# A change to a kernel

A Trainium2 kernel in Tile for eight cores. Each change is traced through the code before it is run; then its result is given, and at the end why.

## The inputs

From the reference program:

~~~python
kernel_name = 'mk_conv_attn_hybrid_d2_conv_nchw256_7828d5'
~~~

The reference program's inputs, by name, type and shape, before any split over the cores:

~~~text
x: bfloat16 [8, 256, 32, 32]
L0_conv_w_qkv: bfloat16 [256, 1536]
L0_conv_b_qkv: bfloat16 [1536]
L0_conv_w_out: bfloat16 [512, 256]
L0_conv_b_out: bfloat16 [256]
L1_attn_W: bfloat16 [256, 256]
L1_ffn_router_w: bfloat16 [8, 256]
L1_ffn_w1: bfloat16 [8, 256, 256]
L1_ffn_b1: bfloat16 [8, 256]
L1_ffn_w2: bfloat16 [8, 256, 256]
L1_ffn_b2: bfloat16 [8, 256]
~~~

## The kernel

This version passes the check below. Parts that the changes do not touch are left out, as marked.

~~~python
import concourse.bass as bass
import concourse.tile as tile
from concourse import mybir
from concourse.libnrt import PhysicalAddress, get_dma_mask_from_physical, logical_to_physical_core_id
F32 = mybir.dt.float32
BF16 = mybir.dt.bfloat16
ACTF = mybir.ActivationFunctionType
ALU = mybir.AluOpType
AX = mybir.AxisListType
GROUPS = [list(range(8))]
def input_shard_spec():
    return {"x": (("core_a", "core_b", "hbm"), None, None, None)}
def make_ident(nc, t):
    nc.gpsimd.memset(t, 0.0)
    nc.gpsimd.affine_select(
        out=t, in_=t, compare_op=ALU.not_equal, fill=1.0, base=0,
        pattern=[[-1, 128]], channel_multiplier=1,
    )
def kernel(tc, ins, outs):
    nc = tc.nc
    out = outs[0]
    x = ins["x"]
    w_qkv, b_qkv = ins["L0_conv_w_qkv"], ins["L0_conv_b_qkv"]
    w_out, b_out = ins["L0_conv_w_out"], ins["L0_conv_b_out"]
    W = ins["L1_attn_W"]
    rw, w1, b1, w2, b2 = (ins["L1_ffn_" + n] for n in ("router_w", "w1", "b1", "w2", "b2"))
    H = 8
    PE, ACT, DVE, POOL = (mybir.EngineType.PE, mybir.EngineType.Activation, mybir.EngineType.DVE, mybir.EngineType.Pool)
    with tc.tile_pool(name="const", bufs=1) as cp, \
         tc.tile_pool(name="ps", bufs=1, space=bass.MemoryType.PSUM) as pp:
        def big(n, dt=F32):
            return pp.tile([128, 4096 // (4 if dt == F32 else 2)], dt, name=n, tag="big", bufs=3)
        def mm(n, dt=F32):
            return pp.tile([128, 2048 // (4 if dt == F32 else 2)], dt, name=n, tag="mm", bufs=2)
        xT = cp.tile([128, 2, 1024], BF16, name="xT")
        wq = cp.tile([128, 2, 1536], BF16, name="wq")
        bq_st = cp.tile([128, 2, 64], BF16, name="bq_st")
        wz = cp.tile([128, 512], BF16, name="wz")
# ... lines 39 to 50 left out
        ident = cp.tile([128, 128], BF16, name="ident")
        make_ident(nc, ident[:])
        bv = cp.tile([128, 8, 64], BF16, name="bv")
        nc.gpsimd.dma_start(out=bv[:], in_=b_qkv.rearrange("(h t d) -> h t d", h=8, t=3)[:, 2, :].partition_broadcast(128))
        bo = cp.tile([128, 256], BF16, name="bo")
        nc.gpsimd.dma_start(out=bo[:], in_=b_out[:].partition_broadcast(128))
        wo = cp.tile([128, 8, 256], BF16, name="wo")
# ... lines 58 to 60 left out
        Wt = cp.tile([128, 2, 256], BF16, name="Wt")
        nc.sync.dma_start(out=Wt[:], in_=W.rearrange("(k p) d -> p k d", p=128))
        rb_st = cp.tile([128, 2, 256], BF16, name="rb_st")
# ... lines 64 to 66 left out
        b2t = cp.tile([128, 256], BF16, name="b2t")
        nc.gpsimd.memset(b2t[:], 0.0)
        nc.sync.dma_start(out=b2t[0:8, :], in_=b2[:])
        w1t = cp.tile([128, 8, 2, 256], BF16, name="w1t")
        w2t = cp.tile([128, 8, 2, 256], BF16, name="w2t")
# ... lines 72 to 74 left out
        neghalf = cp.tile([128, 8], F32, name="neghalf")
        nc.gpsimd.memset(neghalf[:], -0.5)
        rev = cp.tile([128, 4, 8], F32, name="rev")
        for e in range(8):
            nc.gpsimd.memset(rev[:, :, e:e + 1], float(8 - e))
        bqT = cp.tile([128, 24], F32, name="bqT")
        rbT = cp.tile([128, 2, 2, 8], BF16, name="rbT")
        b1T = cp.tile([128, 2, 8], F32, name="b1T")
        ones = cp.tile([128, 128], F32, name="ones")
        nc.gpsimd.memset(ones[:], 1.0)
        half = cp.tile([128, 1], F32, name="half")
        nc.gpsimd.memset(half[:], 0.5)
        ibo = cp.tile([128, 128], BF16, name="ibo")
        nc.gpsimd.memset(ibo[:], 1.0 / 128)
        cw = [cp.tile([128, 4, 128], BF16, name=f"cw{g}") for g in range(2)]
        for g in range(2):
            nc.gpsimd.memset(cw[g][:], 0.0)
        PIECES = [(0, 512, (0, 1)), (512, 256, (0, 1)), (768, 256, (0,)), (768, 256, (1,))]
        every = []
        for i, (_, ln, ds) in enumerate(PIECES):
            ev = cp.tile([128, 7, len(ds), ln], BF16, name=f"every{i}")
            nc.gpsimd.memset(ev[:], 0.0)
            every.append(ev)
        q_sb = cp.tile([128, 8, 512], BF16, name="q_sb")
        k_sb = cp.tile([128, 8, 1024], BF16, name="k_sb")
        v_sb = cp.tile([128, 8, 512], BF16, name="v_sb")
        resT = cp.tile([128, 8, 512], BF16, name="resT")
        Z = cp.tile([128, 9, 8], F32, name="Z")
        shift = cp.tile([128, 1], F32, name="shift")
        sched = tc.manual_schedule(engines={PE, ACT, DVE, POOL})
        sched.__enter__()
        def proj_q(h, on_act=False):
            ps = mm("psq")
            for kc in range(2):
# ... lines 109 to 115 left out
        def proj_k(h, hf):
            ps = mm("psk")
            for kc in range(2):
                for dup in range(2):
                    nc.tensor.matmul(ps[dup * 64:dup * 64 + 64, :], lhsT=wq5[:, kc, h, 1, :],
                                     rhs=xT[:, kc, hf * 512:hf * 512 + 512], start=kc == 0, stop=kc == 1)
            nc.vector.tensor_scalar(out=k_sb[:, h, hf * 512:hf * 512 + 512], in0=ps[:], scalar1=bqT[:, 3 * h + 1:3 * h + 2], scalar2=None, op0=ALU.add)
        def proj_v(jt):
            ps = mm("psv")
            for kc in range(2):
                nc.tensor.matmul(ps[:], lhsT=xT[:, kc, jt * 128:jt * 128 + 128], rhs=wq5[:, kc, :, 2, :], start=kc == 0, stop=kc == 1)
            nc.vector.tensor_tensor(out=v_sb[:, jt, :], in0=ps[:], in1=bv[:].rearrange("p h d -> p (h d)"), op=ALU.add)
        osum = {}
        def obank(c):
            t = osum[c // 2]
            o = (c % 2) * 256
            return (t[:, o:o + 256], t[:, 512 + o:512 + o + 256])
        def opre(p):
            t = osum[p] = big("osum")
            for hf in range(2):
                nc.tensor.matmul(t[:, hf * 512:hf * 512 + 512], lhsT=ibo[:], rhs=bo[:].unsqueeze(1).to_broadcast([128, 2, 256]), start=True, stop=False, skip_group_check=True)
            for c in (2 * p, 2 * p + 1):
                for hf in range(2):
                    nt = hf * 4 + c
                    for kc in range(2):
                        nc.tensor.matmul(obank(c)[hf][:, kc * 128:kc * 128 + 128], lhsT=xT[:, kc, nt * 128:nt * 128 + 128], rhs=ident[:], start=False, stop=False, skip_group_check=True)
        def oheads(p, hs):
            for c in (2 * p, 2 * p + 1):
                for h in hs:
                    for hf in range(2):
                        nc.tensor.matmul(obank(c)[hf], lhsT=resT[hf * 64:hf * 64 + 64, h, c * 128:c * 128 + 128], rhs=wo[hf * 64:hf * 64 + 64, h, :],
                                         start=False, stop=h == H - 1, skip_group_check=True)
        with tc.tile_pool(name="P", bufs=2) as Pp, tc.tile_pool(name="sm", bufs=2) as sp:
# ... lines 149 to 155 left out
            zjunk = sp.tile([128, 512], BF16, name="zjunk", bufs=1)
            by_dve = lambda h, jt: 1 <= h <= 6 and jt in (1, 2, 3, 4)
            def qk(s):
                h, jt = divmod(s, 8)
                if jt == 0:
                    Ps[h] = Pp.tile([128, 8, 1024], BF16, name="P")
                ps = sct[s] = big("pss")
                for hf in range(2):
                    nc.tensor.matmul(ps[:, hf * 512:hf * 512 + 512], lhsT=k_sb[hf * 64:hf * 64 + 64, h, jt * 128:jt * 128 + 128],
                                     rhs=q_sb[hf * 64:hf * 64 + 64, h, :], start=True, stop=True)
            def expo(s):
                h, jt = divmod(s, 8)
                acc = {} if by_dve(h, jt) else dict(accum_out=Z[:, h, jt:jt + 1])
                nc.scalar.activation(out=Ps[h][:, jt, :], in_=sct[s][:], func=ACTF.Exp, scale=0.125, **acc)
            def zsum(s):
                h, jt = divmod(s, 8)
                if by_dve(h, jt):
                    nc.vector.tensor_tensor_reduce(out=zjunk[:], in0=Ps[h][:, jt, 0:512], in1=Ps[h][:, jt, 512:1024], scale=1.0, scalar=0.0,
                                                   op0=ALU.add, op1=ALU.add, accum_out=Z[:, h, jt:jt + 1])
            def pv_scale(h):
                rz = sp.tile([128, 8], F32, name="rz")
                nc.vector.reciprocal(rz[:], Z[:, h, :])
                vs = sp.tile([128, 8, 64], BF16, name="vs")
                nc.vector.tensor_tensor(out=vs[:], in0=v_sb[:, :, h * 64:h * 64 + 64], in1=rz[:].unsqueeze(2).to_broadcast([128, 8, 64]), op=ALU.mult)
                pvs[h] = [vs, None]
            def pv_mm(h, jt, src=None):
                vs = pvs[h][0]
                if jt == 0:
                    pvs[h][1] = mm("pspv")
                acc = pvs[h][1]
                P = src if src is not None else Ps[h]
                for hf in range(2):
                    nc.tensor.matmul(acc[hf * 64:hf * 64 + 64, :], lhsT=vs[:, jt, :], rhs=P[:, jt, hf * 512:hf * 512 + 512],
                                     start=jt == 0, stop=jt == 7)
            def pv_out(h, parts=1):
                n = 512 // parts
                for i in range(parts):
                    nc.vector.tensor_copy(resT[:, h, i * n:i * n + n], pvs[h][1][:, i * n:i * n + n])
            def pv_one(h, jt):
                if jt == 0:
                    pvs[h] = [sp.tile([128, 8, 64], BF16, name="vs"), None]
                vs = pvs[h][0]
                rz = sp.tile([128, 1], F32, name="rz1")
                nc.vector.reciprocal(rz[:], Z[:, h, jt:jt + 1])
                nc.vector.tensor_scalar(out=vs[:, jt, :], in0=v_sb[:, jt, h * 64:h * 64 + 64], scalar1=rz[:], scalar2=None, op0=ALU.mult)
                pv_mm(h, jt)
            def l1_shift():
                sq = sp.tile([128, 512], F32, name="sq", bufs=1)
                wf = Wt[:].rearrange("p k d -> p (k d)")
                nc.gpsimd.tensor_tensor(out=sq[:], in0=wf, in1=wf, op=ALU.mult)
                ssq = sp.tile([128, 1], F32, name="ssq")
                nc.vector.tensor_reduce(out=ssq[:], in_=sq[:], axis=AX.X, op=ALU.add)
                ps = mm("pssq")
                nc.tensor.matmul(ps[:, 0:1], lhsT=ones[:], rhs=ssq[:], start=True, stop=True)
                tot = sp.tile([128, 1], F32, name="tot")
                nc.vector.tensor_copy(tot[:], ps[:, 0:1])
                root = sp.tile([128, 1], F32, name="root")
                nc.gpsimd.tensor_tensor(out=root[:], in0=tot[:], in1=half[:], op=ALU.pow)
                nc.gpsimd.tensor_scalar(out=shift[:], in0=root[:], scalar1=-3.2, scalar2=0.0, op0=ALU.mult, op1=ALU.add)
            def stage_small():
                tp = mm("tps", BF16)
                for i in range(2):
                    for k in range(2):
                        j = i * 2 + k
                        nc.tensor.transpose(tp[:, j * 128:j * 128 + 128], rb_st[:, i, k * 128:k * 128 + 128], ident[:])
                tpv = tp[:, 0:512].rearrange("p (i k e) -> p i k e", i=2, k=2)
                nc.vector.tensor_copy(rbT[:], tpv[:, :, :, 0:8])
                nc.vector.tensor_copy(b1T[:], tpv[:, 1, :, 0:8])
            proj_q(0, on_act=True)
            proj_k(0, 0)
            qk(0)
# ... lines 227 to 229 left out
            VJ = {1: [0], 2: [1], 3: [2, 3], 4: [4], 5: [5], 6: [6], 7: [7]}
            for s in range(64):
# ... lines 232 to 239 left out
                if h == 0:
                    for j in VJ.get(jt, []):
                        proj_v(j)
                if h > 0:
                    if jt == 1:
                        pv_scale(h - 1)
                    if jt == (3 if h < 7 else 2):
                        for j in range(4):
                            pv_mm(h - 1, j)
                    if jt == (5 if h < 7 else 3):
                        for j in range(4, 8):
                            pv_mm(h - 1, j)
                        pv_out(h - 1)
                if h == 3 and jt == 7:
                    l1_shift()
                if h == 4 and jt == 7:
                    stage_small()
                if s >= 2:
                    zsum(s - 2)
                if s + 3 < 64:
                    qk(s + 3)
                if h == 7:
                    if jt == 4:
                        for j in range(4):
                            pv_one(7, j)
                    if jt == 5:
                        pv_one(7, 4)
                    if jt == 6:
                        pv_one(7, 5)
                        opre(0)
                        oheads(0, range(7))
                    if jt == 7:
                        pv_one(7, 6)
                        opre(1)
                        pv_one(7, 7)
                        pv_out(7, parts=2)
                        oheads(0, [7])
                        oheads(1, range(8))
        lp = tc.alloc_tile_pool(name="late", bufs=1, reuse_waits="tile")
        t1 = lp.tile([128, 8, 256], F32, name="t1")
        t2 = t1
        xn = lp.tile([128, 8, 258], BF16, name="xn")
        nc.gpsimd.memset(xn[:, :, 256:258], 1.0)
        xnT = lp.tile([128, 2, 1024], BF16, name="xnT")
        zT = lp.tile([128, 2, 1024], BF16, name="zT")
        PT = lp.tile([128, 8, 1024], BF16, name="PT")
        xn2T = [lp.tile([128, 2, 512], BF16, name=f"xn2T{g}") for g in range(2)]
        u = lp.tile([128, 8, 256], BF16, name="u")
        st1 = lp.tile([128, 8, 2], F32, name="st1")
        rs1 = lp.tile([128, 8], F32, name="rs1")
        nm1 = lp.tile([128, 8], F32, name="nm1")
        st2 = lp.tile([128, 8, 2], F32, name="st2")
        rs2 = lp.tile([128, 8], F32, name="rs2")
        nm2 = lp.tile([128, 8], F32, name="nm2")
        RZ = lp.tile([128, 8], F32, name="RZ")
        ge = [lp.tile([128, 2, 512], BF16, name=f"ge{e}") for e in range(8)]
        cbc = [lp.tile([128, 8, 512], BF16, name=f"cbc{g}") for g in range(2)]
        cT = [lp.tile([128, 512], BF16, name=f"cT{g}") for g in range(2)]
        ob = [lp.tile([128, len(ds), ln], BF16, name=f"ob{i}") for i, (_, ln, ds) in enumerate(PIECES)]
        flag = lp.tile([1, 1], mybir.dt.int32, name="flag")
        with tc.tile_pool(name="wk", bufs=2) as wp, tc.tile_pool(name="sm1", bufs=4) as sp, \
             tc.tile_pool(name="dr", bufs=1, space=bass.MemoryType.DRAM) as dp:
            cd = [dp.tile([8, 512], BF16, name=f"cd{g}") for g in range(2)]
            def stats(src, st, nt):
                b6 = sp.tile([128, 6], F32, name="b6")
                nc.vector.bn_stats(b6[:], src)
                nc.vector.bn_aggr(st[:, nt, :], b6[:])
            def rstd(st, rs, nm, sl, eps):
                ve = sp.tile([128, 2], F32, name="ve")
                nc.gpsimd.tensor_scalar(out=ve[:], in0=st[:, sl, 1], scalar1=eps, scalar2=0.0, op0=ALU.add, op1=ALU.add)
                nc.gpsimd.tensor_tensor(out=rs[:, sl], in0=ve[:], in1=neghalf[:, 0:2], op=ALU.pow)
                ng = sp.tile([128, 2], F32, name="ng")
                nc.gpsimd.tensor_scalar(out=ng[:], in0=st[:, sl, 0], scalar1=-1.0, scalar2=0.0, op0=ALU.mult, op1=ALU.add)
                nc.gpsimd.tensor_tensor(out=nm[:, sl], in0=ng[:], in1=rs[:, sl], op=ALU.mult)
            def norm_a(dst, src, nm, rs, nt):
                nc.scalar.activation(out=dst, in_=src, func=ACTF.Identity, bias=nm[:, nt:nt + 1], scale=rs[:, nt:nt + 1])
            def norm_v(dst, src, st, rs, nt):
                nc.vector.tensor_scalar(out=dst, in0=src, scalar1=st[:, nt, 0:1], scalar2=rs[:, nt:nt + 1], op0=ALU.subtract, op1=ALU.mult)
            def pos(nt):
                return (nt % 4) * 2 + nt // 4
            def nat(j):
                return (j % 2) * 4 + j // 2
            def mid():
                for c in range(4):
                    for hf in range(2):
                        stats(obank(c)[hf], st1, hf * 4 + c)
                    rstd(st1, rs1, nm1, slice(c, 8, 4), 1e-5)
                tpa = big("tpa", BF16)
                def tview(c):
                    o = (c % 2) * 1024 + (c // 2) * 512
                    return tpa[:, o:o + 512]
                def xnorm(c, vec):
                    for hf in range(2):
                        nt = hf * 4 + c
                        if hf in vec:
                            norm_v(xn[:, nt, 0:256], obank(c)[hf], st1, rs1, nt)
                        else:
                            norm_a(xn[:, nt, 0:256], obank(c)[hf], nm1, rs1, nt)
                def trans(c):
                    for hf in range(2):
                        for k in range(2):
                            nc.tensor.transpose(tview(c)[:, (k * 2 + hf) * 128:(k * 2 + hf) * 128 + 128], xn[:, hf * 4 + c, k * 128:k * 128 + 128], ident[:])
                def tevac(c, eng):
                    o, i = xnT[:, :, c * 256:c * 256 + 256], tview(c).rearrange("p (k n) -> p k n", k=2)
                    if eng == "a":
                        nc.scalar.copy(out=o, in_=i)
                    else:
                        nc.vector.tensor_copy(o, i)
                def zproj(c):
                    zp = mm("zp")
                    for d in range(2):
                        for k in range(2):
                            nc.tensor.matmul(zp[:, d * 256:d * 256 + 256], lhsT=Wt[:, k, d * 128:d * 128 + 128], rhs=xnT[:, k, c * 256:c * 256 + 256], start=k == 0 and d == 0, stop=k == 1 and d == 1, skip_group_check=True)
                    nc.scalar.copy(out=zT[:, :, c * 256:c * 256 + 256], in_=zp[:].rearrange("p (d n) -> p d n", d=2))
                xnorm(0, ())
                trans(0)
                tevac(0, "a")
                xnorm(1, (1,))
                trans(1)
                zproj(0)
                tevac(1, "v")
                xnorm(2, (1,))
                trans(2)
                zproj(1)
                tevac(2, "v")
                xnorm(3, (1,))
                trans(3)
                zproj(2)
                tevac(3, "v")
                zproj(3)
                for p in range(2):
                    for hf in range(2):
                        n0 = hf * 4 + 2 * p
                        nc.vector.tensor_copy(t1[:, n0:n0 + 2, :], osum[p][:, hf * 512:hf * 512 + 512].rearrange("p (a n) -> p a n", a=2))
            ys = {}
            def y_mm(nt, js):
                for j in js:
                    nc.tensor.matmul(ys[nt], lhsT=PT[:, j, pos(nt) * 128:pos(nt) * 128 + 128], rhs=xn[:, nat(j), 0:257], start=j == 0, stop=j == 7)
            def y_alloc(which):
                if which == 0:
                    for nt in range(2):
                        ys[nt] = mm("psy")[:, 0:257]
                nts = {0: (2, 3), 1: (4, 5), 2: (6, 7)}[which]
                t = big("psyb")
                for i, nt in enumerate(nts):
                    ys[nt] = t[:, i * 512:i * 512 + 257]
            def l1_fast():
                for j in range(8):
                    S = big("S")
                    for hf in range(2):
                        for k in range(2):
                            nc.tensor.matmul(S[:, hf * 512:hf * 512 + 512], lhsT=zT[:, k, j * 128:j * 128 + 128], rhs=xnT[:, k, hf * 512:hf * 512 + 512], start=k == 0, stop=k == 1)
                    nc.scalar.activation(out=PT[:, j, :], in_=S[:], func=ACTF.Exp, bias=shift[:])
                    if j == 1:
                        y_alloc(0)
                    if j >= 1:
                        for nt in range(4):
                            y_mm(nt, [j - 1])
                y_alloc(1)
                y_mm(4, range(7))
                for nt in range(4):
                    y_mm(nt, [7])
                y_mm(4, [7])
            def l1_out(nt):
                y = ys[nt]
                nc.vector.reciprocal(RZ[:, nt:nt + 1], y[:, 256:257])
                nc.vector.scalar_tensor_tensor(out=t2[:, nt, :], in0=y[:, 0:256], scalar=RZ[:, nt:nt + 1], in1=t1[:, nt, :], op0=ALU.mult, op1=ALU.add)
                stats(t2[:, nt, :], st2, nt)
                if nt % 2 == 1:
                    rstd(st2, rs2, nm2, slice(nt - 1, nt + 1), 1e-5)
            xbs = {}
            def norm2(nt, act):
                xb = xbs[nt] = wp.tile([128, 256], BF16, name="xb", bufs=4)
                if act:
                    norm_a(xb[:], t2[:, nt, :], nm2, rs2, nt)
                else:
                    norm_v(xb[:], t2[:, nt, :], st2, rs2, nt)
                nc.gpsimd.tensor_tensor(out=u[:, nt, :], in0=t2[:, nt, :], in1=xb[:], op=ALU.add)
            def trans2(n0, act):
                g, i0 = n0 // 4, n0 % 4
                tp = mm("tpx2", BF16)
                for i in range(2):
                    for k in range(2):
                        nc.tensor.transpose(tp[:, (k * 2 + i) * 128:(k * 2 + i) * 128 + 128], xbs[n0 + i][:, k * 128:k * 128 + 128], ident[:])
                o, s = xn2T[g][:, :, i0 * 128:i0 * 128 + 256], tp[:, 0:512].rearrange("p (k n) -> p k n", k=2)
                if act:
                    nc.scalar.copy(out=o, in_=s)
                else:
                    nc.vector.tensor_copy(o, s)
            B3 = [128, 4, 8]
            def bc(t):
                return t.unsqueeze(2).to_broadcast(B3)
            rt = {}
            def router_a(g):
                ps = mm("psl")
                for i in range(4):
                    for k in range(2):
                        nc.tensor.matmul(ps[:, i * 8:i * 8 + 8], lhsT=xn2T[g][:, k, i * 128:i * 128 + 128], rhs=rbT[:, 0, k, :], start=(i == 0 and k == 0), stop=(i == 3 and k == 1), skip_group_check=True)
                psv = ps[:, 0:32].rearrange("p (t e) -> p t e", t=4)
                m4 = sp.tile([128, 4], F32, name="m4")
                d = sp.tile(B3, F32, name="d")
                nc.vector.tensor_reduce(out=m4[:], in_=psv, axis=AX.X, op=ALU.max)
                nc.vector.tensor_tensor(out=d[:], in0=psv, in1=bc(m4[:]), op=ALU.subtract)
                rt[g] = d
            def router_b(g):
                d = rt[g]
                th = sp.tile(B3, F32, name="th")
                nc.scalar.activation(out=th[:], in_=d[:], func=ACTF.Tanh, scale=0.5)
                key = sp.tile(B3, F32, name="key")
                nc.vector.scalar_tensor_tensor(out=key[:], in0=rev[:], scalar=2e-6, in1=d[:], op0=ALU.mult, op1=ALU.add)
                v8 = sp.tile(B3, F32, name="v8")
                for i in range(4):
                    nc.vector.max(out=v8[:, i, :], in_=key[:, i, :])
                den = sp.tile(B3, F32, name="den")
                nc.vector.tensor_scalar(out=den[:], in0=th[:], scalar1=-1.0, scalar2=1.0, op0=ALU.mult, op1=ALU.add)
                sel = sp.tile(B3, F32, name="sel")
                nc.vector.tensor_tensor(out=sel[:], in0=key[:], in1=v8[:, :, 1:2].to_broadcast(B3), op=ALU.is_ge)
                nc.vector.reciprocal(den[:], den[:])
                E = sp.tile(B3, F32, name="E")
                nc.vector.scalar_tensor_tensor(out=E[:], in0=th[:], scalar=1.0, in1=den[:], op0=ALU.add, op1=ALU.mult)
                s4 = sp.tile([128, 4], F32, name="s4")
                nc.vector.tensor_tensor(out=sel[:], in0=sel[:], in1=E[:], op=ALU.mult)
                nc.vector.tensor_reduce(out=s4[:], in_=E[:], axis=AX.X, op=ALU.add)
                dn = sp.tile([128, 4], F32, name="dn")
                nc.vector.tensor_reduce(out=dn[:], in_=sel[:], axis=AX.X, op=ALU.add)
                nc.vector.scalar_tensor_tensor(out=dn[:], in0=s4[:], scalar=1e-12, in1=dn[:], op0=ALU.mult, op1=ALU.max)
                nc.vector.reciprocal(dn[:], dn[:])
                nc.vector.tensor_tensor(out=cw[g][:, :, 0:8], in0=sel[:], in1=bc(dn[:]), op=ALU.mult)
            def router_c(g):
                tp = mm("tpc", BF16)
                for i in range(4):
                    nc.tensor.transpose(tp[:, i * 128:i * 128 + 128], cw[g][:, i, :], ident[:])
                nc.vector.tensor_copy(cT[g][:], tp[:, 0:512])
                nc.sync.dma_start(out=cd[g][:], in_=cT[g][0:8, :])
                nc.sync.dma_start(out=cbc[g][:, 0:4], in_=cd[g][0:4, :].partition_broadcast(128))
                nc.sync.dma_start(out=cbc[g][:, 4:8], in_=cd[g][4:8, :].partition_broadcast(128))
            def up(g, e):
                hp = big("hp")
                for f in range(2):
                    for k in range(2):
                        nc.tensor.matmul(hp[:, f * 512:f * 512 + 512], lhsT=w1t[:, e, k, f * 128:f * 128 + 128], rhs=xn2T[g][:, k, :], start=k == 0, stop=k == 1)
                for f in range(2):
                    nc.scalar.activation(out=ge[e][:, f, :], in_=hp[:, f * 512:f * 512 + 512], func=ACTF.Gelu, bias=b1T[:, f, e:e + 1])
            def scale(g, e):
                nc.vector.tensor_tensor(out=ge[e][:], in0=ge[e][:], in1=cbc[g][:, e, :].unsqueeze(1).to_broadcast([128, 2, 512]), op=ALU.mult)
            def down(q, e, dst, first):
                for d, ps in dst:
                    for f in range(2):
                        nc.tensor.matmul(ps, lhsT=w2t[:, e, f, d * 128:d * 128 + 128], rhs=ge[e][:, f, q * 256:q * 256 + 256],
                                         start=(e == 0 and f == 0 and d == first), stop=False, skip_group_check=True)
            def finish(g, q, dst):
                for d, ps in dst:
                    for i in range(2):
                        nt = g * 4 + q * 2 + i
                        nc.tensor.matmul(ps[:, i * 128:i * 128 + 128], lhsT=u[:, nt, d * 128:d * 128 + 128], rhs=ident[:], start=False, stop=False, skip_group_check=True)
                    nc.tensor.matmul(ps, lhsT=b2t[:, d * 128:d * 128 + 128], rhs=cT[g][:, q * 256:q * 256 + 256], start=False, stop=True, skip_group_check=True)
            def tail():
                l1_out(0)
                l1_out(1)
                l1_out(2)
                l1_out(3)
                norm2(0, True)
                norm2(1, True)
                y_mm(5, range(8))
                y_alloc(2)
                y_mm(6, range(8))
                trans2(0, True)
                norm2(2, True)
                norm2(3, True)
                l1_out(4)
                l1_out(5)
                y_mm(7, range(8))
                trans2(2, True)
                l1_out(6)
                l1_out(7)
                router_a(0)
                up(0, 0)
                router_b(0)
                norm2(4, False)
                norm2(5, False)
                up(0, 1)
                trans2(4, False)
                norm2(6, False)
                norm2(7, False)
                up(0, 2)
                router_c(0)
                trans2(6, False)
                up(0, 3)
                router_a(1)
                up(0, 4)
                router_b(1)
                up(0, 5)
                up(0, 6)
                router_c(1)
                up(0, 7)
            def check():
                f4 = sp.tile([128, 8], F32, name="f4", bufs=1)
                zf = Z[:, 0:8].rearrange("p a b -> p (a b)")
                nc.vector.tensor_reduce(out=f4[:, 0:1], in_=zf, axis=AX.X, op=ALU.max)
                nc.vector.tensor_reduce(out=f4[:, 1:2], in_=zf, axis=AX.X, op=ALU.min)
                nc.vector.tensor_reduce(out=f4[:, 2:3], in_=RZ[:], axis=AX.X, op=ALU.max)
                nc.vector.tensor_reduce(out=f4[:, 3:4], in_=RZ[:], axis=AX.X, op=ALU.min)
                nc.vector.tensor_scalar(out=f4[:, 4:5], in0=f4[:, 0:1], scalar1=1e33, scalar2=None, op0=ALU.is_gt)
                nc.vector.scalar_tensor_tensor(out=f4[:, 5:6], in0=f4[:, 1:2], scalar=1e-26, in1=f4[:, 4:5], op0=ALU.is_lt, op1=ALU.max)
                nc.vector.scalar_tensor_tensor(out=f4[:, 6:7], in0=f4[:, 2:3], scalar=1e26, in1=f4[:, 5:6], op0=ALU.is_gt, op1=ALU.max)
                nc.vector.scalar_tensor_tensor(out=f4[:, 7:8], in0=f4[:, 3:4], scalar=1e-33, in1=f4[:, 6:7], op0=ALU.is_lt, op1=ALU.max)
                ps = mm("psf")
                nc.tensor.matmul(ps[0:1, 0:1], lhsT=f4[:, 7:8], rhs=ones[:, 0:1], start=True, stop=True)
                nc.vector.tensor_copy(flag[:], ps[0:1, 0:1])
            def l0_safe():
                for h in range(H):
                    nmx = sp.tile([128, 8], F32, name="nmx")
                    for jt in range(8):
                        S = big("S0")
                        for hf in range(2):
                            nc.tensor.matmul(S[:, hf * 512:hf * 512 + 512], lhsT=k_sb[hf * 64:hf * 64 + 64, h, jt * 128:jt * 128 + 128],
                                             rhs=q_sb[hf * 64:hf * 64 + 64, h, :], start=True, stop=True)
                        nc.vector.tensor_reduce(out=nmx[:, jt:jt + 1], in_=S[:], axis=AX.X, op=ALU.max)
                        nc.vector.tensor_scalar(out=nmx[:, jt:jt + 1], in0=nmx[:, jt:jt + 1], scalar1=-0.125, scalar2=None, op0=ALU.mult)
                        nc.scalar.activation(out=PT[:, jt, :], in_=S[:], func=ACTF.Exp, scale=0.125, bias=nmx[:, jt:jt + 1], accum_out=Z[:, h, jt:jt + 1])
                    rz = sp.tile([128, 8], F32, name="rzs")
                    nc.vector.reciprocal(rz[:], Z[:, h, :])
                    vs = wp.tile([128, 8, 64], BF16, name="vss", bufs=1)
                    nc.vector.tensor_tensor(out=vs[:], in0=v_sb[:, :, h * 64:h * 64 + 64], in1=rz[:].unsqueeze(2).to_broadcast([128, 8, 64]), op=ALU.mult)
                    pvs[h] = [vs, None]
                    for jt in range(8):
                        pv_mm(h, jt, PT)
                    pv_out(h)
            def l1_safe():
                for j in range(8):
                    S = big("S1")
                    for hf in range(2):
                        for k in range(2):
                            nc.tensor.matmul(S[:, hf * 512:hf * 512 + 512], lhsT=xnT[:, k, j * 128:j * 128 + 128], rhs=zT[:, k, hf * 512:hf * 512 + 512], start=k == 0, stop=k == 1)
                    nmx = sp.tile([128, 1], F32, name="nmx1")
                    nc.vector.tensor_reduce(out=nmx[:], in_=S[:], axis=AX.X, op=ALU.max)
                    nc.vector.tensor_scalar(out=nmx[:], in0=nmx[:], scalar1=-1.0, scalar2=None, op0=ALU.mult)
                    Pn = wp.tile([128, 1024], BF16, name="Pn", bufs=1)
                    nc.scalar.activation(out=Pn[:], in_=S[:], func=ACTF.Exp, bias=nmx[:])
                    tp = mm("tpp", BF16)
                    for m in range(8):
                        nc.tensor.transpose(tp[:, m * 128:m * 128 + 128], Pn[:, m * 128:m * 128 + 128], ident[:])
                    nc.vector.tensor_copy(PT[:, :, j * 128:j * 128 + 128], tp[:].rearrange("p (m n) -> p m n", m=8))
                y_alloc(0)
                y_alloc(1)
                for nt in range(5):
                    y_mm(nt, range(8))
            mid()
            l1_fast()
            tail()
            check()
            sched.__exit__(None, None, None)
            rv = nc.values_load(flag[0:1, 0:1], min_val=0, max_val=128)
            with tc.If(rv != 0, preferred_fallthrough_block=False):
                l0_safe()
                for p in range(2):
                    opre(p)
                    oheads(p, range(8))
                mid()
                l1_safe()
                tail()
            ov = out.rearrange("b (d p) h w -> p b d (h w)", p=128)
            with tc.collective(replica_groups=GROUPS, shared_outs=[ev[:] for ev in every], sems=len(PIECES)) as tcc:
                def send(i):
                    n0, ln, ds = PIECES[i]
                    for arm in tc.SwitchCoreId([mybir.EngineType.Pool]):
                        rank = arm.logical % 8
                        base = arm.logical - rank
                        me = arm.pa.phys
                        if rank == 0:
                            total = 0
                            for r in range(1, 8):
                                src = logical_to_physical_core_id(base + r, arm.node_id_4, trn_type="TRN2")
                                total += bin(get_dma_mask_from_physical(src, me)).count("1")
                            tcc.wait_entry_barrier(synchronizes=[every[i][:]])
                            tcc.wait_inc(tcc.sems[i], total, acquire=[every[i][:]])
                        else:
                            dst = logical_to_physical_core_id(base, arm.node_id_4, trn_type="TRN2")
                            pa = PhysicalAddress.from_phys(dst, node_id=arm.node_id_4)
                            tcc.remote_dma(
                                every[i][:, rank - 1], ob[i][:],
                                remote_sem=tcc.sems[i], pid=pa.pnc, routing_id=pa.rid,
                                dma_engine_mask=get_dma_mask_from_physical(me, dst),
                            )
                    for j, d in enumerate(ds):
                        eng = nc.sync if d == 0 else nc.scalar
                        eng.dma_start(out=ov[:, 0, d, n0:n0 + ln], in_=ob[i][:, j, :])
                        eng.dma_start(out=ov[:, 1:8, d, n0:n0 + ln], in_=every[i][:, :, j, :])
# ... lines 628 to 662 left out
~~~

## The check

Each version is built for the chip and then run in the instruction-level simulator with its race detector on. The run must end, and the outputs must be finite and agree with the reference within bounds. A version can fail by a data race, a semaphore race, a deadlock, NaN or inf, wrong values, a read of memory that it has not written, or a refusal by the build. The simulator fills memory that was never written with NaN and refuses most reads of bytes that still belong to an earlier tile. Tile gives a tile its slot at its first write; tiles of one tag take their slots in the order in which the code first writes them, while other ready work may be reordered; a deadlock over slots is found when the kernel is built.

## Change 1, to the kernel above

~~~diff
--- before.py
+++ after.py
@@ -191,27 +191,33 @@
                 n = 512 // parts
                 for i in range(parts):
                     nc.vector.tensor_copy(resT[:, h, i * n:i * n + n], pvs[h][1][:, i * n:i * n + n])
-            def pv_one(h, jt):
-                if jt == 0:
+            def pv_few(h, j0, j1):
+                if j0 == 0:
                     pvs[h] = [sp.tile([128, 8, 64], BF16, name="vs"), None]
-                vs = pvs[h][0]
-                rz = sp.tile([128, 1], F32, name="rz1")
-                nc.vector.reciprocal(rz[:], Z[:, h, jt:jt + 1])
-                nc.vector.tensor_scalar(out=vs[:, jt, :], in0=v_sb[:, jt, h * 64:h * 64 + 64], scalar1=rz[:], scalar2=None, op0=ALU.mult)
-                pv_mm(h, jt)
-            def l1_shift():
-                sq = sp.tile([128, 512], F32, name="sq", bufs=1)
-                wf = Wt[:].rearrange("p k d -> p (k d)")
-                nc.gpsimd.tensor_tensor(out=sq[:], in0=wf, in1=wf, op=ALU.mult)
-                ssq = sp.tile([128, 1], F32, name="ssq")
-                nc.vector.tensor_reduce(out=ssq[:], in_=sq[:], axis=AX.X, op=ALU.add)
-                ps = mm("pssq")
-                nc.tensor.matmul(ps[:, 0:1], lhsT=ones[:], rhs=ssq[:], start=True, stop=True)
-                tot = sp.tile([128, 1], F32, name="tot")
-                nc.vector.tensor_copy(tot[:], ps[:, 0:1])
-                root = sp.tile([128, 1], F32, name="root")
-                nc.gpsimd.tensor_tensor(out=root[:], in0=tot[:], in1=half[:], op=ALU.pow)
-                nc.gpsimd.tensor_scalar(out=shift[:], in0=root[:], scalar1=-3.2, scalar2=0.0, op0=ALU.mult, op1=ALU.add)
+                vs, n = pvs[h][0], j1 - j0
+                rz = sp.tile([128, 8], F32, name="rz")
+                nc.vector.reciprocal(rz[:, 0:n], Z[:, h, j0:j1])
+                nc.vector.tensor_tensor(out=vs[:, j0:j1], in0=v_sb[:, j0:j1, h * 64:h * 64 + 64], in1=rz[:, 0:n].unsqueeze(2).to_broadcast([128, n, 64]), op=ALU.mult)
+                for j in range(j0, j1):
+                    pv_mm(h, j)
+            shf = {}
+            def l1_shift(step):
+                if step == 0:
+                    sq = sp.tile([128, 512], F32, name="sq", bufs=1)
+                    wf = Wt[:].rearrange("p k d -> p (k d)")
+                    nc.gpsimd.tensor_tensor(out=sq[:], in0=wf, in1=wf, op=ALU.mult)
+                    shf["sq"] = sq
+                if step == 1:
+                    ssq = shf["ssq"] = sp.tile([128, 1], F32, name="ssq")
+                    nc.vector.tensor_reduce(out=ssq[:], in_=shf["sq"][:], axis=AX.X, op=ALU.add)
+                if step == 2:
+                    ps = mm("pssq")
+                    nc.tensor.matmul(ps[:, 0:1], lhsT=ones[:], rhs=shf["ssq"][:], start=True, stop=True)
+                    tot = sp.tile([128, 1], F32, name="tot")
+                    nc.vector.tensor_copy(tot[:], ps[:, 0:1])
+                    root = sp.tile([128, 1], F32, name="root")
+                    nc.gpsimd.tensor_tensor(out=root[:], in0=tot[:], in1=half[:], op=ALU.pow)
+                    nc.gpsimd.tensor_scalar(out=shift[:], in0=root[:], scalar1=-3.2, scalar2=0.0, op0=ALU.mult, op1=ALU.add)
             def stage_small():
                 tp = mm("tps", BF16)
                 for i in range(2):
@@ -240,41 +246,59 @@
                 if h == 0:
                     for j in VJ.get(jt, []):
                         proj_v(j)
-                if h > 0:
+                if 0 < h < 7:
                     if jt == 1:
                         pv_scale(h - 1)
-                    if jt == (3 if h < 7 else 2):
+                    if jt == 3:
                         for j in range(4):
                             pv_mm(h - 1, j)
-                    if jt == (5 if h < 7 else 3):
+                    if jt == 5:
                         for j in range(4, 8):
                             pv_mm(h - 1, j)
                         pv_out(h - 1)
-                if h == 3 and jt == 7:
-                    l1_shift()
-                if h == 4 and jt == 7:
+                if s == 30:
+                    l1_shift(0)
+                if s == 33:
+                    l1_shift(1)
+                if s == 38:
+                    l1_shift(2)
+                if s == 46:
                     stage_small()
                 if s >= 2:
                     zsum(s - 2)
-                if s + 3 < 64:
+                if h < 7 and s + 3 < 59:
                     qk(s + 3)
                 if h == 7:
+                    if jt == 0:
+                        opre(0)
+                    elif jt < 6:
+                        qk(s + 2)
+                    if jt == 1:
+                        pv_scale(6)
+                        oheads(0, [0, 1, 2])
+                    if jt == 2:
+                        for j in range(4):
+                            pv_mm(6, j)
+                    if jt == 3:
+                        for j in range(4, 8):
+                            pv_mm(6, j)
+                        pv_out(6)
                     if jt == 4:
-                        for j in range(4):
-                            pv_one(7, j)
+                        oheads(0, [3, 4, 5])
                     if jt == 5:
-                        pv_one(7, 4)
+                        pv_few(7, 0, 4)
                     if jt == 6:
-                        pv_one(7, 5)
-                        opre(0)
-                        oheads(0, range(7))
+                        oheads(0, [6])
+                        pv_few(7, 4, 5)
                     if jt == 7:
-                        pv_one(7, 6)
+                        pv_few(7, 5, 6)
                         opre(1)
-                        pv_one(7, 7)
+                        pv_few(7, 6, 7)
+                        oheads(1, [0])
+                        pv_few(7, 7, 8)
                         pv_out(7, parts=2)
                         oheads(0, [7])
-                        oheads(1, range(8))
+                        oheads(1, range(1, 8))
         lp = tc.alloc_tile_pool(name="late", bufs=1, reuse_waits="tile")
         t1 = lp.tile([128, 8, 256], F32, name="t1")
         t2 = t1
@@ -300,16 +324,12 @@
         with tc.tile_pool(name="wk", bufs=2) as wp, tc.tile_pool(name="sm1", bufs=4) as sp, \
              tc.tile_pool(name="dr", bufs=1, space=bass.MemoryType.DRAM) as dp:
             cd = [dp.tile([8, 512], BF16, name=f"cd{g}") for g in range(2)]
-            def stats(src, st, nt):
-                b6 = sp.tile([128, 6], F32, name="b6")
-                nc.vector.bn_stats(b6[:], src)
-                nc.vector.bn_aggr(st[:, nt, :], b6[:])
             def rstd(st, rs, nm, sl, eps):
                 ve = sp.tile([128, 2], F32, name="ve")
                 nc.gpsimd.tensor_scalar(out=ve[:], in0=st[:, sl, 1], scalar1=eps, scalar2=0.0, op0=ALU.add, op1=ALU.add)
-                nc.gpsimd.tensor_tensor(out=rs[:, sl], in0=ve[:], in1=neghalf[:, 0:2], op=ALU.pow)
                 ng = sp.tile([128, 2], F32, name="ng")
                 nc.gpsimd.tensor_scalar(out=ng[:], in0=st[:, sl, 0], scalar1=-1.0, scalar2=0.0, op0=ALU.mult, op1=ALU.add)
+                nc.gpsimd.tensor_tensor(out=rs[:, sl], in0=ve[:], in1=neghalf[:, 0:2], op=ALU.pow)
                 nc.gpsimd.tensor_tensor(out=nm[:, sl], in0=ng[:], in1=rs[:, sl], op=ALU.mult)
             def norm_a(dst, src, nm, rs, nt):
                 nc.scalar.activation(out=dst, in_=src, func=ACTF.Identity, bias=nm[:, nt:nt + 1], scale=rs[:, nt:nt + 1])
@@ -319,58 +339,50 @@
                 return (nt % 4) * 2 + nt // 4
             def nat(j):
                 return (j % 2) * 4 + j // 2
+            def stats2(srcs, st, nts):
+                b6 = [sp.tile([128, 6], F32, name="b6") for _ in srcs]
+                for t, src in zip(b6, srcs):
+                    nc.vector.bn_stats(t[:], src)
+                for t, nt in zip(b6, nts):
+                    nc.vector.bn_aggr(st[:, nt, :], t[:])
             def mid():
+                zps = [mm("zp"), mm("zp")]
+                for i in range(5):
+                    nc.tensor.matmul(zps[0][:], lhsT=wz[:, 0:128], rhs=wz[:], start=True, stop=True)
                 for c in range(4):
-                    for hf in range(2):
-                        stats(obank(c)[hf], st1, hf * 4 + c)
+                    stats2(obank(c), st1, (c, c + 4))
                     rstd(st1, rs1, nm1, slice(c, 8, 4), 1e-5)
                 tpa = big("tpa", BF16)
                 def tview(c):
                     o = (c % 2) * 1024 + (c // 2) * 512
                     return tpa[:, o:o + 512]
-                def xnorm(c, vec):
+                def xnorm(c):
                     for hf in range(2):
                         nt = hf * 4 + c
-                        if hf in vec:
-                            norm_v(xn[:, nt, 0:256], obank(c)[hf], st1, rs1, nt)
-                        else:
-                            norm_a(xn[:, nt, 0:256], obank(c)[hf], nm1, rs1, nt)
+                        norm_a(xn[:, nt, 0:256], obank(c)[hf], nm1, rs1, nt)
                 def trans(c):
                     for hf in range(2):
                         for k in range(2):
                             nc.tensor.transpose(tview(c)[:, (k * 2 + hf) * 128:(k * 2 + hf) * 128 + 128], xn[:, hf * 4 + c, k * 128:k * 128 + 128], ident[:])
-                def tevac(c, eng):
-                    o, i = xnT[:, :, c * 256:c * 256 + 256], tview(c).rearrange("p (k n) -> p k n", k=2)
-                    if eng == "a":
-                        nc.scalar.copy(out=o, in_=i)
-                    else:
-                        nc.vector.tensor_copy(o, i)
+                    nc.vector.tensor_copy(xnT[:, :, c * 256:c * 256 + 256], tview(c).rearrange("p (k n) -> p k n", k=2))
                 def zproj(c):
-                    zp = mm("zp")
+                    zp = zps[c]
                     for d in range(2):
                         for k in range(2):
                             nc.tensor.matmul(zp[:, d * 256:d * 256 + 256], lhsT=Wt[:, k, d * 128:d * 128 + 128], rhs=xnT[:, k, c * 256:c * 256 + 256], start=k == 0 and d == 0, stop=k == 1 and d == 1, skip_group_check=True)
-                    nc.scalar.copy(out=zT[:, :, c * 256:c * 256 + 256], in_=zp[:].rearrange("p (d n) -> p d n", d=2))
-                xnorm(0, ())
-                trans(0)
-                tevac(0, "a")
-                xnorm(1, (1,))
-                trans(1)
-                zproj(0)
-                tevac(1, "v")
-                xnorm(2, (1,))
-                trans(2)
-                zproj(1)
-                tevac(2, "v")
-                xnorm(3, (1,))
-                trans(3)
-                zproj(2)
-                tevac(3, "v")
+                    nc.vector.tensor_copy(zT[:, :, c * 256:c * 256 + 256], zp[:].rearrange("p (d n) -> p d n", d=2))
+                    if c < 2:
+                        zps.append(mm("zp"))
+                for c in range(4):
+                    xnorm(c)
+                    trans(c)
+                    if c:
+                        zproj(c - 1)
                 zproj(3)
                 for p in range(2):
                     for hf in range(2):
                         n0 = hf * 4 + 2 * p
-                        nc.vector.tensor_copy(t1[:, n0:n0 + 2, :], osum[p][:, hf * 512:hf * 512 + 512].rearrange("p (a n) -> p a n", a=2))
+                        nc.scalar.copy(out=t1[:, n0:n0 + 2, :], in_=osum[p][:, hf * 512:hf * 512 + 512].rearrange("p (a n) -> p a n", a=2))
             ys = {}
             def y_mm(nt, js):
                 for j in js:
@@ -400,21 +412,23 @@
                 for nt in range(4):
                     y_mm(nt, [7])
                 y_mm(4, [7])
-            def l1_out(nt):
-                y = ys[nt]
-                nc.vector.reciprocal(RZ[:, nt:nt + 1], y[:, 256:257])
-                nc.vector.scalar_tensor_tensor(out=t2[:, nt, :], in0=y[:, 0:256], scalar=RZ[:, nt:nt + 1], in1=t1[:, nt, :], op0=ALU.mult, op1=ALU.add)
-                stats(t2[:, nt, :], st2, nt)
-                if nt % 2 == 1:
-                    rstd(st2, rs2, nm2, slice(nt - 1, nt + 1), 1e-5)
+            def l1_out(n0):
+                nts = (n0, n0 + 1)
+                for nt in nts:
+                    nc.vector.reciprocal(RZ[:, nt:nt + 1], ys[nt][:, 256:257])
+                for nt in nts:
+                    nc.vector.scalar_tensor_tensor(out=t2[:, nt, :], in0=ys[nt][:, 0:256], scalar=RZ[:, nt:nt + 1], in1=t1[:, nt, :], op0=ALU.mult, op1=ALU.add)
+                stats2([t2[:, nt, :] for nt in nts], st2, nts)
+                rstd(st2, rs2, nm2, slice(n0, n0 + 2), 1e-5)
+            def resid(nt):
+                nc.gpsimd.tensor_tensor(out=u[:, nt, :], in0=t2[:, nt, :], in1=xbs[nt][:], op=ALU.add)
             xbs = {}
             def norm2(nt, act):
-                xb = xbs[nt] = wp.tile([128, 256], BF16, name="xb", bufs=4)
+                xb = xbs[nt] = wp.tile([128, 256], BF16, name="xb", bufs=8)
                 if act:
                     norm_a(xb[:], t2[:, nt, :], nm2, rs2, nt)
                 else:
                     norm_v(xb[:], t2[:, nt, :], st2, rs2, nt)
-                nc.gpsimd.tensor_tensor(out=u[:, nt, :], in0=t2[:, nt, :], in1=xb[:], op=ALU.add)
             def trans2(n0, act):
                 g, i0 = n0 // 4, n0 % 4
                 tp = mm("tpx2", BF16)
@@ -473,8 +487,8 @@
                 nc.sync.dma_start(out=cd[g][:], in_=cT[g][0:8, :])
                 nc.sync.dma_start(out=cbc[g][:, 0:4], in_=cd[g][0:4, :].partition_broadcast(128))
                 nc.sync.dma_start(out=cbc[g][:, 4:8], in_=cd[g][4:8, :].partition_broadcast(128))
-            def up(g, e):
-                hp = big("hp")
+            def up(g, e, hp_tile=None):
+                hp = hp_tile if hp_tile is not None else big("hp")
                 for f in range(2):
                     for k in range(2):
                         nc.tensor.matmul(hp[:, f * 512:f * 512 + 512], lhsT=w1t[:, e, k, f * 128:f * 128 + 128], rhs=xn2T[g][:, k, :], start=k == 0, stop=k == 1)
@@ -493,56 +507,48 @@
                         nt = g * 4 + q * 2 + i
                         nc.tensor.matmul(ps[:, i * 128:i * 128 + 128], lhsT=u[:, nt, d * 128:d * 128 + 128], rhs=ident[:], start=False, stop=False, skip_group_check=True)
                     nc.tensor.matmul(ps, lhsT=b2t[:, d * 128:d * 128 + 128], rhs=cT[g][:, q * 256:q * 256 + 256], start=False, stop=True, skip_group_check=True)
-            def tail():
+            def tail(cb=None, cc=None):
                 l1_out(0)
-                l1_out(1)
                 l1_out(2)
-                l1_out(3)
                 norm2(0, True)
                 norm2(1, True)
                 y_mm(5, range(8))
                 y_alloc(2)
                 y_mm(6, range(8))
+                y_mm(7, range(8))
                 trans2(0, True)
                 norm2(2, True)
                 norm2(3, True)
                 l1_out(4)
-                l1_out(5)
-                y_mm(7, range(8))
+                hp = big("hp")
+                for i in range(4):
+                    nc.tensor.matmul(hp[:, 0:512], lhsT=wz[:, 0:128], rhs=wz[:], start=True, stop=True)
                 trans2(2, True)
+                router_a(0)
+                up(0, 0, hp)
                 l1_out(6)
-                l1_out(7)
-                router_a(0)
-                up(0, 0)
+                if cb:
+                    cb()
                 router_b(0)
+                up(0, 1)
+                if cc:
+                    cc()
                 norm2(4, False)
                 norm2(5, False)
-                up(0, 1)
                 trans2(4, False)
-                norm2(6, False)
-                norm2(7, False)
                 up(0, 2)
-                router_c(0)
-                trans2(6, False)
-                up(0, 3)
-                router_a(1)
-                up(0, 4)
-                router_b(1)
-                up(0, 5)
-                up(0, 6)
-                router_c(1)
-                up(0, 7)
-            def check():
-                f4 = sp.tile([128, 8], F32, name="f4", bufs=1)
+            def check_a():
                 zf = Z[:, 0:8].rearrange("p a b -> p (a b)")
                 nc.vector.tensor_reduce(out=f4[:, 0:1], in_=zf, axis=AX.X, op=ALU.max)
                 nc.vector.tensor_reduce(out=f4[:, 1:2], in_=zf, axis=AX.X, op=ALU.min)
+                nc.vector.tensor_scalar(out=f4[:, 4:5], in0=f4[:, 0:1], scalar1=1e33, scalar2=None, op0=ALU.is_gt)
+                nc.vector.scalar_tensor_tensor(out=f4[:, 5:6], in0=f4[:, 1:2], scalar=1e-26, in1=f4[:, 4:5], op0=ALU.is_lt, op1=ALU.max)
+            def check_b():
                 nc.vector.tensor_reduce(out=f4[:, 2:3], in_=RZ[:], axis=AX.X, op=ALU.max)
                 nc.vector.tensor_reduce(out=f4[:, 3:4], in_=RZ[:], axis=AX.X, op=ALU.min)
-                nc.vector.tensor_scalar(out=f4[:, 4:5], in0=f4[:, 0:1], scalar1=1e33, scalar2=None, op0=ALU.is_gt)
-                nc.vector.scalar_tensor_tensor(out=f4[:, 5:6], in0=f4[:, 1:2], scalar=1e-26, in1=f4[:, 4:5], op0=ALU.is_lt, op1=ALU.max)
                 nc.vector.scalar_tensor_tensor(out=f4[:, 6:7], in0=f4[:, 2:3], scalar=1e26, in1=f4[:, 5:6], op0=ALU.is_gt, op1=ALU.max)
                 nc.vector.scalar_tensor_tensor(out=f4[:, 7:8], in0=f4[:, 3:4], scalar=1e-33, in1=f4[:, 6:7], op0=ALU.is_lt, op1=ALU.max)
+            def check_c():
                 ps = mm("psf")
                 nc.tensor.matmul(ps[0:1, 0:1], lhsT=f4[:, 7:8], rhs=ones[:, 0:1], start=True, stop=True)
                 nc.vector.tensor_copy(flag[:], ps[0:1, 0:1])
@@ -584,11 +590,11 @@
                 y_alloc(1)
                 for nt in range(5):
                     y_mm(nt, range(8))
+            f4 = lp.tile([128, 8], F32, name="f4")
             mid()
+            check_a()
             l1_fast()
-            tail()
-            check()
-            sched.__exit__(None, None, None)
+            tail(check_b, check_c)
             rv = nc.values_load(flag[0:1, 0:1], min_val=0, max_val=128)
             with tc.If(rv != 0, preferred_fallthrough_block=False):
                 l0_safe()
@@ -598,6 +604,23 @@
                 mid()
                 l1_safe()
                 tail()
+            for nt in range(4):
+                resid(nt)
+            router_c(0)
+            norm2(6, False)
+            norm2(7, False)
+            up(0, 3)
+            trans2(6, False)
+            up(0, 4)
+            router_a(1)
+            up(0, 5)
+            router_b(1)
+            for nt in range(4, 8):
+                resid(nt)
+            up(0, 6)
+            up(0, 7)
+            router_c(1)
+            sched.__exit__(None, None, None)
             ov = out.rearrange("b (d p) h w -> p b d (h w)", p=128)
             with tc.collective(replica_groups=GROUPS, shared_outs=[ev[:] for ev in every], sems=len(PIECES)) as tcc:
                 def send(i):
~~~

### Trace

1. Hunks in the diff's order.
 - `pv_one` becomes `pv_few` (tags `vs`, `rz`, mm bank `pspv`). `l1_shift` is split into steps over `sq`, `ssq`, `pssq`.
 - Step loop: `qk`, `opre`, `oheads` and `pv_few` move within h = 7 (tag `big`, 3 slots; tag `mm`, 2 slots).
 - `stats` becomes `stats2`; two Pool operations in `rstd` swap.
 - `mid`: `zps` list, five matmuls on `wz`, evacuations move between ACT and DVE.
 - `l1_out` takes pairs. The add into `u` leaves `norm2` for `resid`; tag `xb` grows from 4 to 8 slots.
 - `up` takes an optional tile; `tail` is shortened and gets callbacks; `check` is split in three; `f4` moves to pool `late`.
 - After the `If` come `resid`, `router_c(0)`, `norm2(6..7)`, the remaining `up` calls and `router_*(1)`; `sched.__exit__` follows them.

2. Are all score tiles still issued once? `if h < 7 and s + 3 < 59` gives `qk` up to 58 (at s = 55). For h = 7, `jt` 1 to 5 issue `qk(s + 2)`: s = 57 gives 59, s = 59 gives 61, s = 61 gives 63. Each of 0 to 63 occurs once, given the calls for 1 and 2 in the left-out lines 227 to 229.

3. Can the `big` slots jam? `osum[0]` comes after pss58 and takes pss56's slot; it then holds it until `mid`. Two slots remain: pss59, issued at s = 57, needs pss57 free, whose reader is `expo(57)`; pss63 at s = 61 needs pss61. `opre(1)` at s = 63 needs pss62. The `expo` calls stand in the left-out lines 232 to 239, but the old `pv_one(7, 7)` at s = 63 needed `expo(63)` by then, so call s is issued by step s. `tpa` then takes pss63's slot. Each release is issued earlier, and no cycle appears.

4. Do `oheads` and `pv_few` read finished data? Heads 0 to 2 are read at s = 57; `resT` of head 5 was copied at s = 53, before `oheads(0, [3, 4, 5])` at s = 60. `pv_out(6)` at s = 59 precedes `oheads(0, [6])` at s = 62. Head 7 follows `pv_out(7, parts=2)`. Bank group 1 gets head 0, then 1 to 7. `pv_few` covers 0-4, 4-5, 5-6, 6-7 and 7-8; with n = 4 the broadcast is `[128, 4, 64]` on both sides. `pv_scale(6)` at s = 57 needs `zsum(52)`, issued at s = 54. Tile orders these reads through the tiles.

5. `l1_shift`: `sq` is written at s = 30, read at 33; `ssq` is read at 38; the Python handles live in `shf`. `shift` is first read in `l1_fast`. `pssq` at s = 38 comes after `pv_out(3)` at s = 37. The order holds.

6. `mid`: `zps[0]` is first written by the matmuls on `wz`, `zps[1]` by `zproj(1)`, the appended tiles by `zproj(2)` and `zproj(3)`, so first writes follow the code order. The warm-up leaves bits set across the bank, but `start=k == 0 and d == 0` clears the whole bank's bits, so the d = 1 columns overwrite; the Trainium skill's PSUM page gives that whole-bank clear. `zproj(2)` needs `zps[0]` evacuated, already issued. The writer of `wz` lies in left-out lines and is not judged. `scalar.copy` from `osum` to SBUF is legal.

7. `tail` slots: after psyb for 2-3, 4-5 and 6-7, `hp` needs the first free, read by `l1_out(2)`, issued earlier. `up(0, 1)` needs `l1_out(4)` and `up(0, 2)` needs `l1_out(6)`; both are earlier. `check_b` reads all eight `RZ` columns after `l1_out(6)`; `f4` columns 4 and 5 come from `check_a`. `psf` is evacuated at once. This closes.

8. `xb` tiles and the moved read. The writer is `xb = xbs[nt] = wp.tile([128, 256], BF16, name="xb", bufs=8)`, which rebinds the dictionary entry at every call. The reader is `nc.gpsimd.tensor_tensor(out=u[:, nt, :], in0=t2[:, nt, :], in1=xbs[nt][:], op=ALU.add)`. Which tile does `xbs[0]` name when `resid(0)` is traced?
 - First `tail(check_b, check_c)`: `norm2` for 0 to 5 makes six tiles, A0 to A5, unconditionally written.
 - Inside `tc.If(rv != 0, ...)`, a Python `with` body that is always traced: `tail()` calls `norm2` for 0 to 5 again, making B0 to B5. Now `xbs[0]` is B0, and so on to `xbs[5]`.
 - After the `If`: `for nt in range(4): resid(nt)` reads B0 to B3; later `resid(4)` and `resid(5)` read B4 and B5. Only 6 and 7 are fresh, from `norm2(6, False)` and `norm2(7, False)`.

9. Are B0 to B5 written when the branch is skipped? Their only writers are the `norm_a` and `norm_v` calls in the traced second `tail`, inside the branch. `flag` counts partitions whose sums leave the range 1e-26 to 1e33, or whose `RZ` leaves 1e-33 to 1e26; ordinary inputs give 0. The writes are therefore skipped, while `resid(0)` runs unconditionally on B0's bytes.

10. Could B's slots happen to hold A's values? With eight slots taken in turn, A0 to A5 use 0 to 5, B0 and B1 use 6 and 7, B2 to B5 use 0 to 3. Slots 6 and 7 have had no `xb` write on the skipped path, so B0's bytes are unwritten or left from an earlier pool; B2's slot holds A0, another token block. Another choice of free slots could line up some addresses, but the bytes would still belong to an A tile, which is a refused read by the stated check. Neither assignment makes the B tiles written.

11. Do other handles suffer the same way? `rt[1]` is set after the `If`. `t2`, `rs2`, `st2`, `xn2T`, `cw`, `cT`, `cbc`, `ge` and `u` are fixed tiles, written on the main path first. `ys` is not read after the branch. In the old `norm2` the add stood beside its producer, so `xbs` never crossed the branch; only `xbs` does now.

12. The `If` now lies inside the manual schedule; it remains a possible refusal and carries no finding. The certain fault on the ordinary path is `resid(0)` reading a tile whose write sits in the skipped branch. It stops the run at that read, before altered values could reach the output comparison. The forecast is an invalid read; wrong values or NaN would be its less likely form, should the stale bytes be accepted.

Verdict before the run: it reads memory that it has not written, or goes out of bounds (chance of passing: 6 in 100).

### Result

The version read memory that it had not written, or went out of bounds.

~~~text
concourse.bass_interp.WorkerFailure: Worker process crashed during simulation: 1 (exit code 1), 2 (exit code 1), 3 (exit code 1), 4 (exit code 1), 5 (exit code 1), 6 (exit code 1), 7 (exit code 1), 8 (exit code 1)
Worker 1 raised RuntimeError: Attempt to read data for sbuf tensor xb_2419 (id: 217) accessed memory that's uninitialized
(The other workers' errors are in this exception's `raised`, and on stderr.)
~~~

## Trying a fix

Step 8 found this fault: the message's xb_2419 is an `xb` tile, likely the one that `xbs[0]` names at `resid(0)` after `norm2` in the branch's `tail()` rebinds it. A repair can give both calls one tile per `nt`; `norm2` is the only place that binds it.

~~~diff
--- before.py
+++ after.py
@@ -425,5 +425,7 @@
             xbs = {}
             def norm2(nt, act):
-                xb = xbs[nt] = wp.tile([128, 256], BF16, name="xb", bufs=8)
+                if nt not in xbs:
+                    xbs[nt] = wp.tile([128, 256], BF16, name="xb", bufs=8)
+                xb = xbs[nt]
                 if act:
                     norm_a(xb[:], t2[:, nt, :], nm2, rs2, nt)
~~~

`norm2` now makes eight tiles for eight slots. Tiles 0 to 5 are written on the main path and rewritten only when the branch runs, as `t2` is; `resid` reads valid bytes either way. No space is added. The remaining risk is a fault hidden so far in the lines after the `If`, now inside the manual schedule, or in left-out lines. The build has already succeeded, which weighs for a pass. Chance of passing: 87 in 100.

The patched version passed the check.

The run confirms that one `xb` tile per `nt`, shared by both traced `tail` calls, removes the unwritten read; nothing else in the change stopped the check. It does not show the path with `flag` nonzero, nor a chip, on which the patched version was not run. The patch cures the fault and gives up no part of the change. Another place is `tail`: adding into `u` there for 0 to 5 would undo part of the move.

## Why change 1 failed

The deciding rule, that a read of unwritten memory is refused, is in the check's description and in the message; that a branch's Python body is traced although its writes may be skipped is plain in the code. In the original kernel the add stood in `norm2` beside its producer, so no `xb` handle crossed the branch. A chip's result would be harmed: by the code, the add into `u` would take wrong bytes. Not run.

The trace in hindsight. The forecast was right, and for the true cause. Steps 8 and 9 decided it: the rebinding inside the traced branch, then the skipped writers.

Step 10's slot assignment was conditional; the message fits unwritten bytes, but does not give the slot.

Steps 2, 3 and 6 leaned on left-out lines: the early `qk` calls, the `expo` calls and the writer of `wz`. Step 12 left the `If` inside the manual schedule open; the build accepted it, since the simulation started, and the patched version keeps it and passes.

To carry over. When a read is moved past a conditional block, check whether code traced inside the block rebinds the Python handle it uses to a tile written only there.
